# Pass 2 start-up: zeroing of the `tile_0` buffers moved to the Vector engine, and the first tile fill of image 0 split into two parts

A Trainium2 kernel in raw Bass, reviewed for correctness before it was run.

## The reference

~~~python
import numpy as np
import jax
import jax.numpy as jnp
def _softmax(x, axis=-1):
    return jax.nn.softmax(x, axis=axis)
def _gelu(x):
    return jax.nn.gelu(x, approximate=True)
def _silu(x):
    return jax.nn.silu(x)
def _sigmoid(x):
    return jax.nn.sigmoid(x)
def _layernorm(x, axis=-1, eps=1e-5):
    m = jnp.mean(x, axis=axis, keepdims=True)
    v = jnp.var(x, axis=axis, keepdims=True)
    return (x - m) / jnp.sqrt(v + eps)
def _scatter_add(tgt, idx, src, axis=0):
    return tgt.at[idx].add(src)
def _segment_sum(src, seg, n):
    return jax.ops.segment_sum(src, seg, n)
kernel_name = 'mk_conv_preact_d2_conv_nhwc64_85dc10'
def setup_inputs(seed: int = 0):
    np.random.seed(seed)
    _w = jnp.asarray
    def _rec_inputs():
        import jax
        import jax.numpy as jnp
        _gk = jax.random.key(seed)
        x = -0.000125 + 0.9999 * jax.random.normal(jax.random.fold_in(_gk, 1), (8, 256, 256, 64), jnp.float32)
        return x
    x = _rec_inputs()
    def _L0_conv_setup():
        import jax, jax.numpy as jnp
        import numpy as np
        MODES = 16
        DIMS = 2
        WIDTH = 64
        key = jax.random.key(seed)
        k1, k2, k3, k4 = jax.random.split(key, 4)
        scale = 1.0 / (np.sqrt(2.0) * WIDTH * WIDTH)
        bound = np.sqrt(1.0 / WIDTH)
        x = jax.random.normal(k1, (8, 256, 256, WIDTH), dtype=jnp.float32)
        conv = scale * jax.random.normal(k2, (2, MODES, MODES, WIDTH, WIDTH), dtype=jnp.float32)
        skip_kernel = jax.random.uniform(k3, (WIDTH, WIDTH), minval=-bound, maxval=bound, dtype=jnp.float32)
        skip_bias = jax.random.uniform(k4, (WIDTH,), minval=-bound, maxval=bound, dtype=jnp.float32)
        return {'x': x, 'conv': conv, 'skip_kernel': skip_kernel, 'skip_bias': skip_bias}
    _L0_conv_all = _L0_conv_setup()
    _L0_conv_in = {k: v for k, v in _L0_conv_all.items() if k in ('conv', 'skip_kernel', 'skip_bias', )}
    del _L0_conv_all
    def _L1_conv_setup():
        import jax, jax.numpy as jnp
        import numpy as np
        def _complex_matmul_2d(a, w):
            wr, wi = (w[..., 0], w[..., 1])
            ar, ai = (jnp.real(a), jnp.imag(a))
            out_r = jnp.einsum('bixy,ioxy->boxy', ar, wr) - jnp.einsum('bixy,ioxy->boxy', ai, wi)
            out_i = jnp.einsum('bixy,ioxy->boxy', ai, wr) + jnp.einsum('bixy,ioxy->boxy', ar, wi)
            return out_r + 1j * out_i
        key = jax.random.key(seed)
        ks = jax.random.split(key, 5)
        B, M, N, C, NM = (16, 256, 256, 64, 32)
        x = jax.random.normal(ks[0], (B, M, N, C), dtype=jnp.float32)
        fw_scale = 1.0 / (C * C) ** 0.5 * 0.5
        fw1 = jax.random.normal(ks[1], (C, C, NM, NM, 2), dtype=jnp.float32) * fw_scale
        fw2 = jax.random.normal(ks[2], (C, C, NM, NM, 2), dtype=jnp.float32) * fw_scale
        W = jax.random.normal(ks[3], (C, C), dtype=jnp.float32) * (1.0 / C ** 0.5)
        b = jnp.zeros((C,), dtype=jnp.float32)
        return {'x': x, 'fw1': fw1, 'fw2': fw2, 'W': W, 'b': b}
    _L1_conv_all = _L1_conv_setup()
    _L1_conv_in = {k: v for k, v in _L1_conv_all.items() if k in ('fw1', 'fw2', 'W', 'b', )}
    del _L1_conv_all
    return {
        "x": x,
        "L0_conv_conv": _L0_conv_in["conv"],
        "L0_conv_skip_kernel": _L0_conv_in["skip_kernel"],
        "L0_conv_skip_bias": _L0_conv_in["skip_bias"],
        "L1_conv_fw1": _L1_conv_in["fw1"],
        "L1_conv_fw2": _L1_conv_in["fw2"],
        "L1_conv_W": _L1_conv_in["W"],
        "L1_conv_b": _L1_conv_in["b"],
    }
def reference(x, L0_conv_conv, L0_conv_skip_kernel, L0_conv_skip_bias, L1_conv_fw1, L1_conv_fw2, L1_conv_W, L1_conv_b):
    import jax
    import jax.numpy as jnp
    def _L0_conv_ref(x, conv, skip_kernel, skip_bias):
        import jax, jax.numpy as jnp
        import numpy as np
        MODES = 16
        DIMS = 2
        WIDTH = 64
        spatial = x.shape[-DIMS - 1:-1]
        w = conv[0] + 1j * conv[1]
        x_ft = jnp.fft.rfftn(x, axes=(-3, -2))
        x_ft_trunc = x_ft[..., :MODES, :MODES, :]
        out_trunc = jnp.einsum('bxyi,xyio->bxyo', x_ft_trunc, w)
        out_ft = jnp.zeros(x_ft.shape[:-1] + (WIDTH,), dtype=x_ft.dtype)
        out_ft = out_ft.at[..., :MODES, :MODES, :].set(out_trunc)
        spectral = jnp.fft.irfftn(out_ft, s=spatial, axes=(-3, -2))
        skip = x @ skip_kernel + skip_bias
        return spectral + skip
    def _L1_conv_ref(x, fw1, fw2, W, b):
        import jax, jax.numpy as jnp
        import numpy as np
        def _complex_matmul_2d(a, w):
            wr, wi = (w[..., 0], w[..., 1])
            ar, ai = (jnp.real(a), jnp.imag(a))
            out_r = jnp.einsum('bixy,ioxy->boxy', ar, wr) - jnp.einsum('bixy,ioxy->boxy', ai, wi)
            out_i = jnp.einsum('bixy,ioxy->boxy', ai, wr) + jnp.einsum('bixy,ioxy->boxy', ar, wi)
            return out_r + 1j * out_i
        B, M, N, C = x.shape
        nm = fw1.shape[2]
        O = fw1.shape[1]
        xt = jnp.transpose(x, (0, 3, 1, 2))
        scale_fwd = jnp.sqrt(jnp.asarray(M * N, dtype=jnp.float32))
        x_ft = jnp.fft.rfft2(xt, s=(M, N)) / scale_fwd
        a = x_ft[:, :, :nm, :nm]
        blk1 = _complex_matmul_2d(a, fw1)
        blk2 = _complex_matmul_2d(a, fw2)
        out_ft = jnp.zeros((B, O, N, M // 2 + 1), dtype=x_ft.dtype)
        out_ft = out_ft.at[:, :, :nm, :nm].set(blk1)
        out_ft = out_ft.at[:, :, N - nm:, :nm].set(blk2)
        out = jnp.fft.irfft2(out_ft, s=(N, M))
        scale_bwd = jnp.sqrt(jnp.asarray(N * (M // 2 + 1), dtype=jnp.float32))
        out = out / scale_bwd
        out = jnp.transpose(out, (0, 2, 3, 1))
        res = out @ W + b
        return jax.nn.relu(res + out)
    def _gn(v, G=32, eps=1e-5):
        B_, H_, W_, C_ = v.shape
        g = v.reshape(B_, H_, W_, G, C_ // G)
        m = jnp.mean(g, axis=(1, 2, 4), keepdims=True)
        s = jnp.var(g, axis=(1, 2, 4), keepdims=True)
        return ((g - m) / jnp.sqrt(s + eps)).reshape(v.shape)
    def _ln_c(v, eps=1e-6):
        m = jnp.mean(v, axis=-1, keepdims=True)
        s = jnp.var(v, axis=-1, keepdims=True)
        return (v - m) / jnp.sqrt(s + eps)
    def _ln_t(v, eps=1e-5):
        m = jnp.mean(v, axis=-1, keepdims=True)
        s = jnp.var(v, axis=-1, keepdims=True)
        return (v - m) / jnp.sqrt(s + eps)
    def _to_tokens(v):
        B_, H_, W_, C_ = v.shape
        return v.reshape(B_, H_ * W_, C_)
    def _from_tokens(t, like):
        return t.reshape(like.shape)
    x = x + _L0_conv_ref(_gn(x), L0_conv_conv, L0_conv_skip_kernel, L0_conv_skip_bias)
    x = x + _L1_conv_ref(_gn(x), L1_conv_fw1, L1_conv_fw2, L1_conv_W, L1_conv_b)
    return x
_drawn_inputs = setup_inputs
def setup_inputs(seed=0):
    import zlib
    import numpy as np
    out = dict(_drawn_inputs(seed))
    spreads = {'L1_conv_b': (0.0, 0.1)}
    factors = {'L0_conv_conv': 200.0, 'L1_conv_fw1': 200.0, 'L1_conv_fw2': 200.0, 'L1_conv_W': 200.0}
    for name, (base, spread) in spreads.items():
        noise = np.random.default_rng([zlib.crc32(name.encode()), seed]).standard_normal(out[name].shape)
        drawn = base * np.exp(spread * noise) if base else spread * noise
        out[name] = jnp.asarray(drawn.astype(out[name].dtype))
    for name, factor in factors.items():
        out[name] = (out[name] * factor).astype(out[name].dtype)
    return out
~~~

## The kernel before

This version passed the check below.

Parts that the change does not touch are left out, as marked.

~~~python
from contextlib import ExitStack
import numpy as np
import concourse.bass as bass
from concourse import mybir
F32 = mybir.dt.float32
F16 = mybir.dt.float16
ALU = mybir.AluOpType
ACT = mybir.ActivationFunctionType
AX = mybir.AxisListType
N = 256
C = 64
P = 128
HALVES = N // P
K0 = 16
K1 = 32
EPS = 1e-5
CW = 16
QUADS = 4
ROW_W = 8
TURN_C = 4
COLUMN_K = 8
KC = 4
OH = C // 2
class Memory:
    def __init__(self, nc):
        self.nc, self.stack = nc, ExitStack()
    def sb(self, name, shape, dt=F32):
        return self.stack.enter_context(self.nc.sbuf_tensor(name, shape, dt))
    def ps(self, name, shape, dt=F32):
        return self.stack.enter_context(self.nc.psum_tensor(name, shape, dt))
    def sem(self, name):
        return self.stack.enter_context(self.nc.semaphore(name))
# ... lines 33 to 36 left out
def pass_1(nc, B, x, modes, lent, gram, constants, rows_dft, cols_dft, eye):
    with Memory(nc) as m:
# ... lines 39 to 63 left out
        STEPS = P // CW
        HALF_STEPS = 2 * STEPS
        TURN_STEPS = C // (2 * TURN_C)
# ... lines 67 to 73 left out
        LAST = B - 1
# ... lines 75 to 81 left out
        def _(sp):
            with sp.Fori(0, B) as b:
                for t in range(STEPS):
                    for i in range(QUADS):
                        hh, blk = divmod(i, 2)
                        sp.wait_ge(low, (b * STEPS + t) * QUADS + i + 1)
                        sp.dma_start(
                            stage[t % 2][i][:, :, :],
# ... lines 90 to 94 left out
        def _(act):
            def split(b, t, i):
                act.wait_ge(landed[t % 2][i], 16 * (b * (STEPS // 2) + t // 2 + 1))
                if i == 0:
                    act.wait_ge(parts_used, b * STEPS + t + 1)
                nc.scalar.activation(parts[t % 2][:, i, :, 0:C], stage[t % 2][i][:, :, :], ACT.Copy).then_inc(high, 1)
            def take_rows(b, parity, t, lag):
                act.wait_ge(rows_ready, 2 * (b * STEPS + t) + 1)
# ... lines 103 to 150 left out
        def _(dve):
# ... lines 152 to 161 left out
            def split(b, t, i):
                dve.wait_ge(high, (b * STEPS + t) * QUADS + i + 1)
                v = parts[t % 2]
                nc.vector.tensor_tensor(v[:, i, :, C:2 * C], stage[t % 2][i][:, :, :], v[:, i, :, 0:C],
                                        ALU.subtract).then_inc(low, 1)
            def take_rows(b, parity, t, lag):
                dve.wait_ge(rows_ready, 2 * (b * STEPS + t) + 2)
# ... lines 169 to 221 left out
        @block.gpsimd
        def _(pool):
            for n, (dst, src) in enumerate(constants):
                pool.dma_start(dst, src).then_inc(constants_landed if n else rows_dft_landed, 16)
            pool.wait_ge(constants_landed, 16 * (len(constants) - 1))
        @block.tensor
        def _(pe):
            def row_products(b, t, half):
# ... lines 230 to 232 left out
                for hh in range(HALVES):
                    if half == 0:
                        pe.wait_ge(low, (b * STEPS + t) * QUADS + 2 * (hh + 1) + 2 * QUADS)
                    for p, q in ((0, 0), (0, 1), (1, 0)):
                        for blk in range(2):
# ... lines 238 to 314 left out
def norm_0(nc, B, gram, apply, planes_d, x1, fw, fw_first, fw_second, landed, w):
    MODES = K0 * K0
    MC = 64
    MB = 32
    XB = 8
    KH = K0 // 2
    with Memory(nc) as m:
# ... lines 322 to 330 left out
        A = m.sb("A", [P, B, C])
# ... lines 332 to 336 left out
        S = m.sb("S", [P, 2, KH, B, K0])
# ... lines 338 to 383 left out
        BANKS = MODES // MB
        PIECES = 2 * B
# ... lines 386 to 415 left out
        @block.gpsimd
        def _(pool):
            for d, other in ((0, 1), (1, 0)):
                nc.gpsimd.memset(both[d * C:(d + 1) * C, :, :, other, :], 0.0).then_inc(both_zeroed, 1)
            for d, other in ((slice(0, C), 1), (slice(C, P), 0)):
                nc.gpsimd.memset(apply[d, :, :, :, other], 0.0).then_inc(zeroed, 1)
            pool.wait_ge(rstd_ready, 1)
            for q in range(2):
                dst, src, scale = input_modes(1, 1, q)
                for k in range(KH):
                    nc.gpsimd.tensor_tensor(dst[:, k], src[:, k], scale.unsqueeze(1).to_broadcast([C, K0, B]),
                                            ALU.mult).then_inc(input_pool, 1)
            pool.wait_ge(zeroed, 2)
            pool.wait_ge(both_ready, 4)
            for d in range(2):
                half = slice(d * C, (d + 1) * C)
                for part in range(2):
                    nc.gpsimd.tensor_copy(apply[half, :, part, :, d], both[half, part, :, d, :]).then_inc(apply_ready, 1)
            pool.wait_ge(apply_ready, 4)
            for t in range(6):
                pool.wait_ge(plane_taken, 2 * (t + 1))
                high, low = plane_slots(t)
                nc.gpsimd.tensor_tensor(low, planes[t % 2][:, :, :], high, ALU.subtract).then_inc(plane_split, 1)
                plane = t // 2
                if t % 2 == 1:
                    pool.wait_ge(plane_split, t + 1)
                    for first, row, g in {0: ((0, 0, 0),), 1: ((1, K0, 0), (0, 0, 1)), 2: ((1, K0, 1),)}[plane]:
                        for part in range(2):
# ... lines 444 to 447 left out
        def _(act):
            for n in range(2):
                act.wait_ge(var_ready, n + 1)
                nc.scalar.activation(std[:, :], var[:, :], ACT.Sqrt).then_inc(std_ready, 1)
                if n == 1:
# ... lines 453 to 458 left out
                    break
                def high(t):
                    nc.scalar.activation(xm_parts[t % 2][:, 0, :], piece(t), ACT.Copy, scale=1 / 16).then_inc(xm_high, 1)
                high(0)
# ... lines 463 to 487 left out
        def _(dve):
# ... lines 489 to 574 left out
            step(nc.vector.tensor_copy(S_weighted[:, :, :, :, 0], S[:, :, :, :, 0]))
            step(nc.vector.tensor_scalar(flat(S_real), flat(S_weighted), 0.5, None, ALU.mult))
            nc.vector.tensor_copy(S_real[0:C, 0, 0, :, 0], S[0:C, 0, 0, :, 0])
            step(nc.vector.memset(S_real[0:C, 1, 0, :, 0], 0.0))
# ... lines 579 to 595 left out
            for d in range(2):
                nc.vector.tensor_scalar(sums[d * C:(d + 1) * C, 0, :], x1[0:C, :, 0, 0, 0], 1 / N, None,
                                        ALU.mult).then_inc(sums_ready, 1)
            nc.vector.tensor_scalar(sums[:, 1, :], cross_sum[:, :], 2 / N / N, None, ALU.mult).then_inc(sums_ready, 1)
            norm(1)
            nc.vector.scalar_tensor_tensor(out=x1[0:C, :, 0, 0, 0], in0=means[0:C, 0, :], scalar=float(-N),
                                           in1=x1[0:C, :, 0, 0, 0], op0=ALU.mult, op1=ALU.add).then_inc(centered, 1)
            dve.wait_ge(centered, 1)
            for b in range(5):
                v = x1[:, b, :, :, :].rearrange("p x r y -> p (x r y)")
                nc.vector.tensor_scalar(v, v, rstd[:, b:b + 1], None, ALU.mult).then_inc(x1_ready[0], 1)
        @block.tensor
        def _(pe):
# ... lines 609 to 660 left out
            for t in range(6):
# ... lines 662 to 669 left out
                for x in range(XB):
                    half = slice(q * C, (q + 1) * C)
                    last = nc.tensor.matmul(ps_plane[t % 2][0:B * K0, x, :],
                                            S[half, r, x, :, :].rearrange("c b y -> c (b y)"), w["eye"][half, half],
# ... lines 674 to 678 left out
ROWS = ROWS_1 + 2 * K0 - 1
S1 = slice(2, P, 4)
C1_AGAIN = slice(3, P, 4)
C0 = slice(0, P, 8)
S0 = slice(1, P - 8, 8)
C1_FIRST = P - 7
def spread(j, n):
    return slice(j, j + 8 * (n - 1) + 1, 8)
PARTS_IN = 8
def relay_part(copy, D, by_channel, n):
    part = slice(n * C // PARTS_IN, (n + 1) * C // PARTS_IN)
    v = by_channel[:, part, :]
    for dst, src in ((v[:, :, S1], D[:, SIN_1:ROWS_1, part]), (v[:, :, C1_AGAIN], D[:, COS_1 + 1:SIN_1, part]),
                     (v[:, :, C0], D[:, COS_0:SIN_0, part]), (v[:, :, S0], D[:, SIN_0:ROWS, part])):
        copy(dst, src.rearrange("p k c -> p c k"))
    copy(v[:, :, C1_FIRST], D[:, COS_1, part])
    return copy(v.rearrange("p c (a e) -> p c a e", e=8)[:, :, :, 4:6],
                D[:, COS_1 + 1:SIN_1, part].rearrange("p (a e) c -> p c a e", e=2))
PROJECT_SCALE = 1.0 / (N * float(np.sqrt(np.float32(N * (N // 2 + 1)))))
def mix_project(nc, B, x1, fw, weights, landed, planes_1, w):
    SL = 2
    MG = K1 // 4
    R = 2 * 2 * B
    PASSES = C // OH
    CHUNKS_1 = K1 // KC
    CHUNK_STEPS = PASSES * KC
    STEPS = CHUNKS_1 * CHUNK_STEPS
    LOADS = CHUNKS_1 * PASSES
    BANKS = 4
    FLUSH = 8
    HB = B // 2
# ... lines 710 to 719 left out
    def turn_at(step):
        chunk, s = divmod(step - KC - 1, CHUNK_STEPS)
        return chunk * KC + s if 0 <= chunk < CHUNKS_1 and s < KC else None
    def project_at(step):
        chunk, s = divmod(step - KC - 2, CHUNK_STEPS)
        if not 0 <= chunk < CHUNKS_1:
            return []
        return [k for k, at in ((chunk * KC, 0), (chunk * KC + 2, 2), (chunk * KC + 1, 3), (chunk * KC + 3, 4),
                                (K1 if chunk == CHUNKS_1 - 1 else None, 4)) if at == s and k is not None]
    order = [k for step in range(STEPS + 8) for k in project_at(step)]
    number = {k: n for n, k in enumerate(order)}
# ... lines 731 to 737 left out
    with Memory(nc) as m:
        blocks = [m.sb(f"blocks{i}", [P, 2, 2, B, K1]) for i in range(KC)]
        mixed = [m.sb(f"mixed{i}", [P, MG, 2, C]) for i in range(KC)]
        T = [m.sb(f"mix_turned{i}", [P, 2, 2, B, K1]) for i in range(KC + 1)]
# ... lines 742 to 774 left out
        def row_pieces(blk, h):
            first, end = rows_of(blk)[0], rows_of(blk)[-1] + 1
            if h == 0:
                return slice(COS_1 + first, COS_1 + end), slice(0, end - first)
            skip = 1 if first == 0 else 0
            return slice(SIN_1 + first + skip - 1, SIN_1 + end - 1), slice(skip, end - first)
        def store(eng, blk, h, signal):
            eng.wait_ge(out_high, rows_done(blk))
            eng.wait_ge(out_low, rows_done(blk))
            rows, places = row_pieces(blk, h)
            for q in range(2):
                for bh in range(2):
                    eng.dma_start(planes_1[bh, :, q, :, rows, :].rearrange("p g k c -> p g (k c)"),
                                  out[blk % 2][:, q, bh, :, h, places, :].rearrange("p g k c -> p g (k c)")
                                  ).then_inc(signal[blk % 2], 16)
        def stores_of(i):
            return 64 * len([blk for blk in range(K1 // FLUSH + 1) if blk % 2 == i])
        @block.sync
        def _(sp):
# ... lines 794 to 798 left out
            for i in range(2):
                sp.wait_ge(stored[i], stores_of(i))
        @block.gpsimd
        def _(pool):
            def place(slot):
                f = slot % KC % 2
                half = slice(f * C, (f + 1) * C)
                if slot >= KC:
                    pool.wait_ge(ready, slot // KC * CHUNK_STEPS - KC + slot % KC + 1)
                nc.gpsimd.tensor_copy(blocks[slot % KC][half, f, :, :, :].rearrange("p r b y -> p b r y"),
                                      x1[half, :, x_of(f, slot) // 2, :, :]).then_inc(placed_pool, 1)
            for i in range(KC):
                place(i)
                nc.gpsimd.memset(blocks[i][0:C, 1, :, :, :], 0.0).then_inc(zeroed_pool, 1)
            for slot in range(KC, K1):
                place(slot)
        @block.scalar
        def _(act):
# ... lines 817 to 837 left out
            for step in range(STEPS + 8):
# ... lines 839 to 842 left out
                slot = turn_at(step)
                if slot is not None:
                    take_turn(slot)
                if step % KC == KC - 1 and step // KC + SL < LOADS:
# ... lines 847 to 850 left out
        def _(dve):
            def place(slot):
                f = 1 - slot % KC % 2
                src = slice((1 - f) * C, (2 - f) * C)
                nc.vector.tensor_copy(blocks[slot % KC][f * C:(f + 1) * C, f, :, :, :].rearrange("p r b y -> p b r y"),
                                      x1[src, :, x_of(f, slot) // 2, :, :]).then_inc(placed_dve, 1)
            def take_low(k):
                blk, at = divmod(k, FLUSH)
# ... lines 859 to 878 left out
            for d in range(2):
                half = slice(d * C, (d + 1) * C)
                nc.vector.tensor_tensor(W_eye[half, :], w["W"][half, :], w["eye"][half, half], ALU.add).then_inc(table_cleared, 1)
            nc.vector.memset(table[:, :, :, :, :, :], 0.0).then_inc(table_cleared, 1)
            nc.vector.memset(first_y[:, :], 0.0).then_inc(table_cleared, 1)
            dve.wait_ge(table_cleared, 4)
            for f in range(2):
                for r in range(2):
                    for part in range(2):
                        for h in range(2):
                            half, g = slice(part * C, (part + 1) * C), (r + part + h) % 2
                            minus = (r, part) == (1, 1) if h == 0 else ((r, part) == (0, 0)) != (f == 1)
                            nc.vector.tensor_scalar(table[half, f, r, g, h, :], W_eye[half, :], -1.0 if minus else 1.0, None,
                                                    ALU.mult).then_inc(table_ready, 1)
            nc.vector.memset(first_y[:, 0::K1], 1.0).then_inc(table_ready, 1)
            nc.vector.tensor_scalar(bias_n[:, :], w["bias"][:, :], N / PROJECT_SCALE, None, ALU.mult).then_inc(table_ready, 1)
            for step in range(STEPS + 8):
                for k in project_at(step):
# ... lines 897 to 900 left out
        def _(pe):
# ... lines 902 to 936 left out
                if n == 0:
                    pe.wait_ge(table_ready, 18)
                if n >= 2:
                    pe.wait_ge(out_low, n - 1)
                for bh in range(2):
                    pairs = [(f, r) for f in terms(k) for r in range(2)]
                    for f, r in pairs:
                        last = nc.tensor.matmul(
                            ps_out[n % 2][:, bh, :, :, :].rearrange("p g h c -> p (g h c)"),
                            turned(slot_of(f, k))[:, f, r, bh * HB:(bh + 1) * HB, :].rearrange("p b y -> p (b y)"),
                            table[:, f, r, :, :, :].rearrange("p g h c -> p (g h c)"), start=((f, r) == pairs[0]),
                            stop=((f, r) == pairs[-1] and k > 0))
                    if k == 0:
                        last = nc.tensor.matmul(ps_out[n % 2][:, bh, 0, 0, :], first_y[0:1, :], bias_n[0:1, :],
                                                start=False, stop=True)
                last.then_inc(out_ready, 1)
            for step in range(STEPS + 8):
                for k in project_at(step):
                    project(k)
                slot = turn_at(step)
                if slot is not None:
                    turn(slot)
                if step < STEPS:
                    mix(step)
WB = 128
BLOCKS = N // WB
COPIES = 7
W2 = 32
UW = 8
UNITS = W2 // UW
CHUNKS = HALVES * N // W2
U = CHUNKS * UNITS
UB = U // BLOCKS
X_SLOTS = 4
Y_SLOTS = 4
GC = 4
GROUPS_2 = C // GC
LAST_TABLES = ("eye", "waves_w", "waves_h1", "waves_h0")
TURN_GROUPS = 2
FIRST_PARTS = {"dve": (0, 2, 4, 6), "act": (1, 5), "pool": (3, 7)}
PARTS_2 = GROUPS_2 // TURN_GROUPS
TILE_SHAPE = [P, WB // UW, C, UW]
def pass_2(nc, B, x, y, apply, planes_0, planes_1, w):
    with Memory(nc) as m:
        high_tile = [m.sb(f"high_tile{t}", TILE_SHAPE, F16) for t in range(BLOCKS)]
        low_tile = [m.sb(f"low_tile{t}", TILE_SHAPE, F16) for t in range(BLOCKS)]
        tile_0 = [m.sb(f"tile_0{t}", TILE_SHAPE, F16) for t in range(BLOCKS)]
        x_in = [m.sb(f"x_in{i}", [P, W2, C]) for i in range(X_SLOTS)]
        D = m.sb("planes_in", [P, ROWS, C], F16)
        by_channel = m.sb("by_channel", [P, C, P], F16)
        turned = [m.sb(f"x_turned{i}", [P, 2, UW // 2, P], F16) for i in range(2)]
        relu = [m.sb(f"relu{i}", [P, UW, C]) for i in range(2)]
        y_out = [m.sb(f"y_out{i}", [P, W2, C]) for i in range(Y_SLOTS)]
        ps_col = [m.ps(f"ps_col{i}", [P, WB // UW, GC, UW]) for i in range(2)]
        ps_turn = [m.ps(f"ps_xt{i}", [P, UW // 2, P]) for i in range(2)]
        ps_y = [m.ps(f"ps_y{i}", [P, C, UW]) for i in range(2)]
        ps_wave = [m.ps(f"ps_wave{i}", [P, C, UW]) for i in range(2)]
        tiles_cleared = m.sem("tiles_cleared")
        planes_cleared = m.sem("planes_cleared")
        planes_landed = m.sem("planes_landed")
        first_turned = {eng: m.sem(f"first_planes_turned_{eng}") for eng in FIRST_PARTS}
        planes_turned = m.sem("planes_turned")
        col_ready = m.sem("col_ready")
        col_high = m.sem("col_high")
        col_taken = m.sem("col_taken")
        tiles_filled = m.sem("tiles_filled")
        x_landed = [m.sem(f"x_landed{i}") for i in range(X_SLOTS)]
        turn_ready = m.sem("x_turn_ready")
        turn_high = m.sem("x_turn_high")
        turn_split = m.sem("x_turn_split")
        wave_ready = m.sem("wave_ready")
        relu_ready = m.sem("relu_ready")
        y_ready = m.sem("y_ready")
        y_done = m.sem("y_done")
        y_stored = [m.sem(f"y_stored{i}") for i in range(Y_SLOTS)]
        block = m.stack.enter_context(nc.Block())
        def chunk_at(ch):
            return ch // HALVES, ch % HALVES
        def group_of(u):
            t, g = divmod(u, UB)
            return (t == 1, 1 - t, g) if g < GROUPS_2 else None
        def group_number(b, t, g):
            return (b * BLOCKS + t) * GROUPS_2 + g
        @block.sync
        def _(sp):
            def load(b, ch):
                wq, hh = chunk_at(ch)
                sp.wait_ge(turn_ready, (b * CHUNKS + ch + 1) * UNITS)
                sp.dma_start(x_in[ch % X_SLOTS][:, :, :],
                             x[bass.ds(b, 1), hh * P:(hh + 1) * P, wq * W2:(wq + 1) * W2, :]
                             .rearrange("o h w c -> h (o w) c")).then_inc(x_landed[ch % X_SLOTS], 16)
            def image(b, last):
                for ch in range(CHUNKS):
# ... lines 1030 to 1034 left out
                    if ch + X_SLOTS < CHUNKS:
                        load(b, ch + X_SLOTS)
                    elif not last:
                        load(b + 1, ch + X_SLOTS - CHUNKS)
            for i in range(Y_SLOTS):
                sp.sem_inc(y_stored[i], 1)
            sp.wait_ge(planes_landed, 32)
            for n in range(X_SLOTS):
                load(0, n)
            for b in range(B):
                image(b, b == B - 1)
            for i in range(Y_SLOTS):
                sp.wait_ge(y_stored[i], 16 * B * CHUNKS // Y_SLOTS + 1)
        def columns_of(v, g):
            return v[:, :, g * GC:(g + 1) * GC, :].rearrange("p k c w -> p k (c w)")
        def column_bank(b, t, g):
            if (b, t) == (0, 0) and g % 4 >= 2:
                return ps_wave[g % 2][:, :, :].rearrange("p (k c) w -> p k c w", c=GC)
            return ps_col[g % 2]
        @block.gpsimd
        def _(pool):
            def load_planes(b):
                if b == 1:
                    for eng, mine in FIRST_PARTS.items():
                        pool.wait_ge(first_turned[eng], len(mine))
                elif b > 1:
                    pool.wait_ge(planes_turned, PARTS_2 * (b - 1))
                bh, at = b // 4, b % 4 * K1
                pool.dma_start(D[:, 0:ROWS_1, :].rearrange("p k c -> p (k c)"),
                             planes_1[bh, at:at + K1].rearrange("y q g k c -> (y q g) (k c)")).then_inc(planes_landed, 16)
                pool.dma_start(D[0:4 * K0, ROWS_1:, :].rearrange("p k c -> p (k c)"),
                             planes_0[b].rearrange("y q g k c -> (y q g) (k c)")).then_inc(planes_landed, 16)
            def fill_tiles(b, t):
                pool.wait_ge(col_taken, group_number(b, t, GROUPS_2 - 1) + 3)
                high, low, zero = high_tile[t], low_tile[t], tile_0[t]
                for dst, src in ((low[C1_AGAIN], high[S1]),
                                 (zero[spread(0, K0)], high[C0]), (zero[spread(1, K0 - 1)], high[S0]),
                                 (zero[spread(2, K0)], low[C0]), (zero[spread(3, K0 - 1)], low[S0]),
                                 (zero[spread(4, K0 - 1)], high[spread(8, K0 - 1)]), (zero[spread(5, K0 - 1)], high[S0])):
                    pool.dma_start(dst, src).then_inc(tiles_filled, 16)
            load_planes(0)
            nc.gpsimd.memset(tile_0[0][:, :, :, :], 0.0).then_inc(tiles_cleared, 1)
            pool.wait_ge(planes_cleared, 1)
            pool.wait_ge(planes_landed, 32)
            for n in FIRST_PARTS["pool"]:
                relay_part(nc.gpsimd.tensor_copy, D, by_channel, n).then_inc(first_turned["pool"], 1)
            nc.gpsimd.memset(tile_0[1][:, :, :, :], 0.0).then_inc(tiles_cleared, 1)
            pool.wait_ge(tiles_cleared, BLOCKS)
            fill_tiles(0, 0)
            for b in range(1, B):
                fill_tiles(b - 1, 1)
                load_planes(b)
                pool.wait_ge(planes_landed, 32 * (b + 1))
                pool.wait_ge(col_ready, group_number(b - 1, BLOCKS - 1, GROUPS_2 - 1) + 1)
                for n in range(PARTS_2):
                    relay_part(nc.gpsimd.tensor_copy, D, by_channel, n).then_inc(planes_turned, 1)
                fill_tiles(b, 0)
            fill_tiles(B - 1, 1)
        @block.scalar
        def _(act):
            def columns(b, t, g):
                act.wait_ge(col_ready, group_number(b, t, g) + 1)
                nc.scalar.activation(columns_of(high_tile[t], g),
                                     column_bank(b, t, g)[:, :, :, :].rearrange("p k c w -> p k (c w)"), ACT.Copy, scale=1 / 16).then_inc(col_high, 1)
            def split(b, u):
                act.wait_ge(turn_ready, b * U + u + 1 + X_SLOTS * UNITS)
                act.wait_ge(y_ready, b * U + u + 1)
                nc.scalar.activation(turned[u % 2][:, 0, :, :], ps_turn[u % 2][:, :, :], ACT.Copy).then_inc(turn_high, 1)
            def image(b, last):
                for u in range(U):
                    if u + 1 < U:
                        split(b, u + 1)
                    elif not last:
                        split(b + 1, 0)
                    act.wait_ge(wave_ready, b * U + u + 1)
                    act.wait_ge(y_done, b * U + u + 1)
                    nc.scalar.activation(relu[u % 2][:, :, :], ps_wave[u % 2][:, :, :].rearrange("p c w -> p w c"), ACT.Relu,
                                         scale=1 / 16).then_inc(relu_ready, 1)
                    if group_of(u):
                        ahead, t, g = group_of(u)
                        if not ahead:
                            columns(b, t, g)
                        elif not last:
                            columns(b + 1, t, g)
            def copy(dst, src):
                return nc.scalar.activation(dst, src, ACT.Copy)
            act.sem_inc(relu_ready, 2)
            act.wait_ge(planes_cleared, 1)
# ... lines 1123 to 1131 left out
        def _(dve):
# ... lines 1133 to 1135 left out
            def columns(b, t, g):
                dve.wait_ge(col_high, group_number(b, t, g) + 1)
                nc.vector.scalar_tensor_tensor(out=columns_of(low_tile[t], g), in0=column_bank(b, t, g)[:, :, :, :].rearrange("p k c w -> p k (c w)"),
                                               scalar=1 / 16, in1=columns_of(high_tile[t], g),
                                               op0=ALU.mult, op1=ALU.subtract).then_inc(col_taken, 1)
            def split(b, u):
                dve.wait_ge(turn_high, b * U + u + 1)
                v = turned[u % 2]
                nc.vector.tensor_tensor(v[:, 1, :, :], ps_turn[u % 2][:, :, :], v[:, 0, :, :],
                                        ALU.subtract).then_inc(turn_split, 1)
            def image(b, last):
                for u in range(U):
                    if u + 1 < U:
                        split(b, u + 1)
                    elif not last:
                        split(b + 1, 0)
                    ch, j = divmod(u, UNITS)
                    if group_of(u):
                        ahead, t, g = group_of(u)
                        if not ahead:
                            columns(b, t, g)
                        elif not last:
                            columns(b + 1, t, g)
                    if j == 0:
                        dve.wait_ge(y_stored[ch % Y_SLOTS], b * (16 * CHUNKS // Y_SLOTS) + 16 * (ch // Y_SLOTS) + 1)
                    dve.wait_ge(relu_ready, b * U + u + 3)
                    dve.wait_ge(y_ready, b * U + u + 3)
                    nc.vector.scalar_tensor_tensor(out=y_out[ch % Y_SLOTS][:, j * UW:(j + 1) * UW, :],
                                                   in0=ps_y[u % 2][:, :, :].rearrange("p c w -> p w c"), scalar=1 / 16,
                                                   in1=relu[u % 2][:, :, :],
                                                   op0=ALU.mult, op1=ALU.add).then_inc(y_done, 1)
            nc.vector.memset(D[4 * K0:, ROWS_1:, :], 0.0).then_inc(planes_cleared, 1)
            dve.wait_ge(planes_cleared, 1)
            dve.wait_ge(planes_landed, 32)
            for g in range(GROUPS_2):
                for n in {0: (0, 2), 2: (4,), 6: (6,)}.get(g, ()):
                    relay_part(nc.vector.tensor_copy, D, by_channel, n).then_inc(first_turned["dve"], 1)
                columns(0, 0, g)
            split(0, 0)
            for b in range(B):
                image(b, b == B - 1)
        @block.tensor
        def _(pe):
            pe.sem_inc(turn_ready, X_SLOTS * UNITS)
            pe.sem_inc(y_ready, 2)
            def turn(b, u):
                ch, j = divmod(u, UNITS)
                if j == 0:
                    pe.wait_ge(x_landed[ch % X_SLOTS], 16 * (b * (CHUNKS // X_SLOTS) + ch // X_SLOTS + 1))
                pe.wait_ge(turn_split, b * U + u + 1)
                for k in range(UW // 2):
                    at = j * UW + 2 * k
                    last = nc.tensor.transpose(ps_turn[u % 2][:, k, :], x_in[ch % X_SLOTS][:, at:at + 2, :]
                                               .rearrange("p w c -> p (w c)"), w["eye"][:, :])
                last.then_inc(turn_ready, 1)
            def columns(b, t, g):
                if (b, t) != (0, 0):
                    pe.wait_ge(col_taken, group_number(b, t, g) + 1)
                elif g >= 4:
                    pe.wait_ge(col_taken, g - 1)
                if t == 0 and g % TURN_GROUPS == 0:
                    n = g // TURN_GROUPS
                    if b == 0:
                        for eng, mine in FIRST_PARTS.items():
                            if n in mine:
                                pe.wait_ge(first_turned[eng], mine.index(n) + 1)
                    else:
                        pe.wait_ge(planes_turned, PARTS_2 * (b - 1) + n + 1)
                for c in range(GC):
                    for q in range(2):
                        last = nc.tensor.matmul(column_bank(b, t, g)[:, :, c, :], by_channel[:, g * GC + c, :],
                                                w["waves_w"][:, q, t * WB:(t + 1) * WB], start=(q == 0), stop=(q == 1))
                last.then_inc(col_ready, 1)
            def image(b, last):
                for u in range(U):
                    ch, j = divmod(u, UNITS)
                    wq, hh = chunk_at(ch)
                    t = u // UB
                    w0 = wq * W2 + j * UW - t * WB
                    high, low, zero = (v[t][:, w0 // UW, :, :] for v in (high_tile, low_tile, tile_0))
                    if u + 1 < U:
                        turn(b, u + 1)
                    elif not last:
                        turn(b + 1, 0)
                    if u % UB == 0:
                        pe.wait_ge(tiles_filled, 16 * COPIES * (b * BLOCKS + t + 1))
                    pe.wait_ge(relu_ready, b * U + u + 1)
                    for q, v in enumerate((high, low)):
                        mm = nc.tensor.matmul(ps_wave[u % 2][:, :, :], w["waves_h1"][:, hh, q, :], v,
                                              start=(q == 0), stop=(q == 1))
                    mm.then_inc(wave_ready, 1)
                    pe.wait_ge(y_done, b * U + u + 1)
                    nc.tensor.matmul(ps_y[u % 2][:, :, :], w["waves_h0"][:, hh, :], zero, start=True, stop=False)
                    if group_of(u):
                        ahead, tt, g = group_of(u)
                        if not ahead:
                            columns(b, tt, g)
                        elif not last:
                            columns(b + 1, tt, g)
                    pe.wait_ge(turn_split, b * U + u + 3)
                    for k in range(UW // 2):
                        for n, (p, q) in enumerate(((0, 0), (0, 1), (1, 0))):
                            mm = nc.tensor.matmul(
                                ps_y[u % 2][:, :, 2 * k:2 * k + 2], turned[u % 2][:, p, k, :],
                                apply[:, bass.ds(b, 1), q, :, :].rearrange("p o c w -> p (o c) w"),
                                start=False, stop=(n == 2 and k == UW // 2 - 1))
                    mm.then_inc(y_ready, 1)
            for g in range(GROUPS_2):
                columns(0, 0, g)
            turn(0, 0)
            for b in range(B):
                image(b, b == B - 1)
def dft_constants():
# ... lines 1249 to 1251 left out
    def angle(n, k):
        return 2 * np.pi * ((n[:, None] * k[None, :]) % N) / N
    t = {}
    n = np.arange(N)
    a = angle(n, np.arange(K1))
    cos, sin = np.cos(a), np.sin(a)
    e = np.concatenate([cos, -sin], 1)
    t["rows_dft"] = parts(e.reshape(HALVES, P, 2 * K1).transpose(1, 0, 2))
    e = np.stack([np.concatenate([cos, -sin], 1), np.concatenate([sin, cos], 1)], 1)
    t["cols_dft"] = e.reshape(HALVES, P, 2, 2 * K1).transpose(1, 0, 2, 3).astype(np.float32)
    a = angle(np.arange(K1), n)
    weight = np.where(np.arange(K1) > 0, 2.0, 1.0)[:, None]
    e = np.concatenate([weight * np.cos(a), -weight * np.sin(a)], 0)
    t["waves_w"] = parts(np.stack([e, e], 0).reshape(2, 2, K1, N).transpose(2, 0, 1, 3).reshape(P, N))
    k = np.arange(K1 + 1)
    a = angle(k, n).reshape(K1 + 1, HALVES, P)
    rows = parts(np.concatenate([np.cos(a), -np.sin(a[1:])], 0))
    high, low = rows[:, :, 0], rows[:, :, 1]
    e = np.zeros((P, HALVES, 2, P), np.float16)
    e[C1_FIRST] = high[COS_1][:, None]
    e.reshape(P // 8, 8, HALVES, 2, P)[:, 4:6] = high[COS_1 + 1:SIN_1].reshape(P // 8, 2, HALVES, 1, P)
    e[S1] = high[SIN_1:][:, :, None]
    e[C1_AGAIN, :, 0], e[C1_AGAIN, :, 1] = low[COS_1 + 1:SIN_1], low[SIN_1:]
    t["waves_h1"] = e
    high, low = (np.concatenate([v[:K0], v[SIN_1:SIN_1 + K0 - 1]], 0) for v in (high, low))
    e = np.zeros((P, HALVES, P), np.float16)
    for j in (0, 2):
        e[spread(j, K0)], e[spread(j + 1, K0 - 1)] = high[:K0], high[K0:]
    e[spread(4, K0 - 1)], e[spread(5, K0 - 1)] = low[1:K0], low[K0:]
    t["waves_h0"] = e
    eye = np.eye(P, dtype=np.float32)
# ... lines 1283 to 1285 left out
    c = np.arange(P)
    same = (c[:, None] % C == c[None, :] % C)
    t["sum_parts"] = np.stack([same, 2 * same], 1).astype(np.float32)
    t["pair_mean"] = (((c[:, None] % C // 2) == (c[None, :] % C) // 2) * 0.25).astype(np.float32)
    return t
def two_fourier_layers(nc, x, conv, skip_kernel, skip_bias, fw1, fw2, W, bias, y, tables):
    B = x.shape[0]
    scratch = {}
    for name, shape, dt in (("planes_0", (B, K0, 2, 2, ROWS - ROWS_1, C), F16),
                            ("planes_1", (2, P, 2, 2, ROWS_1, C), F16)):
        scratch[name] = nc.dram_tensor(name, shape, dt, kind="Internal").ap()
# ... lines 1297 to 1324 left out
def kernel(x, L0_conv_conv, L0_conv_skip_kernel, L0_conv_skip_bias, L1_conv_fw1, L1_conv_fw2, L1_conv_W, L1_conv_b):
# ... lines 1326 to 1331 left out
    def take(name, a, kind="ExternalInput"):
        a = np.ascontiguousarray(a)
        arrays[name] = a
        return nc.dram_tensor(name, a.shape, mybir.dt.from_np(a.dtype), kind=kind).ap()
    args = [take(f"in_{name}", a) for name, a in given.items()]
    tables = {name: take(f"table_{name}", a) for name, a in dft_constants().items()}
    y = nc.dram_tensor("out_y", np.shape(x), F32, kind="ExternalOutput").ap()
# ... lines 1339 to 1341 left out
~~~

## The change

The change shortens the wait before the first output unit of pass 2. The two `tile_0` clears move from the GpSimd queue to the Vector engine, so GpSimd reaches its relay parts and tile copies sooner. The first fill of block 0 is split: the seven copies for units 0 to 3 go out first and signal `first_filled`, and the seven for units 4 to 15 signal `tiles_filled` as before. TensorE starts image 0 on `first_filled` and waits for the rest only at the first unit that needs it.

~~~diff
--- before.py
+++ after.py
@@ -960,8 +960,9 @@
                     mix(step)
 WB = 128
 BLOCKS = N // WB
 COPIES = 7
+FIRST_UNITS = 4
 W2 = 32
 UW = 8
 UNITS = W2 // UW
 CHUNKS = HALVES * N // W2
@@ -998,8 +999,9 @@
         planes_turned = m.sem("planes_turned")
         col_ready = m.sem("col_ready")
         col_high = m.sem("col_high")
         col_taken = m.sem("col_taken")
+        first_filled = m.sem("first_tiles_filled")
         tiles_filled = m.sem("tiles_filled")
         x_landed = [m.sem(f"x_landed{i}") for i in range(X_SLOTS)]
         turn_ready = m.sem("x_turn_ready")
         turn_high = m.sem("x_turn_high")
@@ -1063,25 +1065,24 @@
                 pool.dma_start(D[:, 0:ROWS_1, :].rearrange("p k c -> p (k c)"),
                              planes_1[bh, at:at + K1].rearrange("y q g k c -> (y q g) (k c)")).then_inc(planes_landed, 16)
                 pool.dma_start(D[0:4 * K0, ROWS_1:, :].rearrange("p k c -> p (k c)"),
                              planes_0[b].rearrange("y q g k c -> (y q g) (k c)")).then_inc(planes_landed, 16)
-            def fill_tiles(b, t):
+            def fill_tiles(b, t, units=slice(0, WB // UW), signal=None):
                 pool.wait_ge(col_taken, group_number(b, t, GROUPS_2 - 1) + 3)
-                high, low, zero = high_tile[t], low_tile[t], tile_0[t]
+                high, low, zero = (v[t][:, units, :, :] for v in (high_tile, low_tile, tile_0))
                 for dst, src in ((low[C1_AGAIN], high[S1]),
                                  (zero[spread(0, K0)], high[C0]), (zero[spread(1, K0 - 1)], high[S0]),
                                  (zero[spread(2, K0)], low[C0]), (zero[spread(3, K0 - 1)], low[S0]),
                                  (zero[spread(4, K0 - 1)], high[spread(8, K0 - 1)]), (zero[spread(5, K0 - 1)], high[S0])):
-                    pool.dma_start(dst, src).then_inc(tiles_filled, 16)
+                    pool.dma_start(dst, src).then_inc(signal or tiles_filled, 16)
             load_planes(0)
-            nc.gpsimd.memset(tile_0[0][:, :, :, :], 0.0).then_inc(tiles_cleared, 1)
             pool.wait_ge(planes_cleared, 1)
             pool.wait_ge(planes_landed, 32)
             for n in FIRST_PARTS["pool"]:
                 relay_part(nc.gpsimd.tensor_copy, D, by_channel, n).then_inc(first_turned["pool"], 1)
-            nc.gpsimd.memset(tile_0[1][:, :, :, :], 0.0).then_inc(tiles_cleared, 1)
             pool.wait_ge(tiles_cleared, BLOCKS)
-            fill_tiles(0, 0)
+            fill_tiles(0, 0, slice(0, FIRST_UNITS), first_filled)
+            fill_tiles(0, 0, slice(FIRST_UNITS, WB // UW))
             for b in range(1, B):
                 fill_tiles(b - 1, 1)
                 load_planes(b)
                 pool.wait_ge(planes_landed, 32 * (b + 1))
@@ -1164,8 +1165,10 @@
                                                    in0=ps_y[u % 2][:, :, :].rearrange("p c w -> p w c"), scalar=1 / 16,
                                                    in1=relu[u % 2][:, :, :],
                                                    op0=ALU.mult, op1=ALU.add).then_inc(y_done, 1)
             nc.vector.memset(D[4 * K0:, ROWS_1:, :], 0.0).then_inc(planes_cleared, 1)
+            nc.vector.memset(tile_0[0][:, :, :, :], 0.0).then_inc(tiles_cleared, 1)
+            nc.vector.memset(tile_0[1][:, :, :, :], 0.0).then_inc(tiles_cleared, 1)
             dve.wait_ge(planes_cleared, 1)
             dve.wait_ge(planes_landed, 32)
             for g in range(GROUPS_2):
                 for n in {0: (0, 2), 2: (4,), 6: (6,)}.get(g, ()):
@@ -1216,9 +1219,11 @@
                     if u + 1 < U:
                         turn(b, u + 1)
                     elif not last:
                         turn(b + 1, 0)
-                    if u % UB == 0:
+                    if (b, u) == (0, 0):
+                        pe.wait_ge(first_filled, 16 * COPIES)
+                    elif u % UB == 0 or (b, u) == (0, HALVES * FIRST_UNITS):
                         pe.wait_ge(tiles_filled, 16 * COPIES * (b * BLOCKS + t + 1))
                     pe.wait_ge(relu_ready, b * U + u + 1)
                     for q, v in enumerate((high, low)):
                         mm = nc.tensor.matmul(ps_wave[u % 2][:, :, :], w["waves_h1"][:, hh, q, :], v,
~~~

## The check

The check is the build for the chip, then a run in the instruction-level simulator with its race detector on. The run must end, and the outputs must be finite and agree with the reference within bounds. The ways it can end:

A. it passes
B. a data race: two accesses to the same memory (SBUF, PSUM or DRAM) that nothing orders, a PSUM bank conflict among them
C. a semaphore race: a wait that different increments can meet, or an increment or clear that is not ordered with a wait and can change what the wait sees
D. deadlock or hang: instructions wait on each other for ever, whether the build finds the cycle, the simulator stops, or the run times out
E. NaN or inf turns up in an output or on the way
F. wrong values: finite, but they differ from the reference by more than the check allows
G. a read of memory that was never written or still holds another tile's data, or an access out of bounds
H. the build refuses the kernel: no space, an operand or instruction that the hardware rules do not allow, or a check of the builder such as low-precision accumulation
I. the chip stops the program with an error

## The review, before the run

**Which units TensorE reads before the second wait.** The unit index is `w0 // UW` with `w0 = wq * W2 + j * UW - t * WB`.
- For u = 0..3, wq = 0 and hh = 0, so the units are 0..3. For u = 4..7, hh = 1 and the units are 0..3 again.
- u = 8 is the first step with wq = 1, and it reads unit 4.
- `HALVES * FIRST_UNITS` is 8, so the wait sits exactly at the first unit outside the early slice.

**Counts.**
- `first_filled` receives 7 × 16 = 112, and the wait is `16 * COPIES` = 112.
- `tiles_filled` receives 112 from the second part. At (0, 8), t = 0 and the wait is 112.
- At u = 32 the wait is 224, met by `fill_tiles(0, 1)`. At image 1, u = 0 it is 336. Later values are unchanged because the early part never touches `tiles_filled`.

**Could other increments satisfy the wait at u = 8?** `fill_tiles(0, 1)` also increments `tiles_filled`, but it waits for `col_taken` of 31 + 3 = 34. That needs `columns(0, 1, 15)`, which TensorE issues at u = 15, after it has passed u = 8. The 112 can come only from the second part.

**Tile memory during overlap.** While TensorE reads units 0..3 (bytes 0..4095 of each partition), the second part reads and writes units 4..15 (bytes 4096..16383). These are disjoint in the free dimension. `by_channel` already has engines writing some channel ranges while TensorE reads others, so slice-level separation is an established pattern here. Columns computed at u = 0..7 go to `high_tile[1]` and `low_tile[1]`, not to block 0.

**Reuse of block 0.** `columns(1, 0, g)` rewrites `high_tile[0]` from u = 32. TensorE has by then waited on both semaphores, and its `col_ready` carries that order to ScalarE and VectorE. The next `fill_tiles(1, 0)` is ordered through `col_taken`.

**Clearing.** The Vector memsets cover both whole `tile_0` buffers. GpSimd still has `pool.wait_ge(tiles_cleared, BLOCKS)` before any copy, and both increments now come from VectorE. TensorE's reads of partitions that no copy fills follow through `tiles_cleared`, then the DMA, then `first_filled` or `tiles_filled`. No partition is left unwritten. The first memset in VectorE's order is still the one for `planes_cleared`, so the relay waits keep their meaning.

**PSUM.** `columns(0, 0, g)` borrows the `ps_wave` banks. The old wait at u = 0 implied that all sixteen groups had been taken. `first_filled` implies it too, since the early fill also waits for `col_taken` of 15 + 3 = 18.

**Deadlock.** The Vector memsets wait on nothing new. GpSimd issues both parts before it waits for 34. Steps u = 0..7 need nothing from GpSimd beyond the early part. No cycle appears.

**Shapes and build.**
- `v[t][:, units, :, :]` stays four-dimensional, and `low[C1_AGAIN]` then steps only dim 0. Both sides of each copy have the same unit count.
- Rows are 4096 or 12288 contiguous bytes, against 16384 before.
- Partial indexing and stepped slicing of an access pattern occur elsewhere, as in `planes_0[b]` and `v[:, :, S1]`.
- One more semaphore is needed. Pass 2 uses about thirty, and the Trainium skill's overview gives 256 per core.
- `signal or tiles_filled` relies on a semaphore handle being truthy. A false one would leave `first_filled` at zero and hang TensorE, but nothing suggests that.

**Numerics.** The copied values, matmul order and scales are unchanged.

**Least trusted place.** The concurrent second part of `fill_tiles(0, 0)` beside TensorE's reads of the same three tensors deserves the least trust. It is safe as long as accesses are compared by byte range, and the ranges do not meet.

A 0.91, B 0.03, C 0.015, D 0.015, E 0.003, F 0.01, G 0.007, H 0.008, I 0.002.

Forecast: A

## The result

The version passed the check.

## An earlier try

An earlier version of this change failed with a semaphore race:

~~~text
SemaphoreRace: PE (I-17900) waits for semaphore $190 tiles_filled >= 112, which can be met by Pool (I-10393) (incremented it to 16), Pool (I-10394) (incremented it to 32), Pool (I-10395) (incremented it to 48), Pool (I-10396) (incremented it to 64), Pool (I-10397) (incremented it to 80), Pool (I-10398) (incremented it to 96), Pool (I-10399) (incremented it to 112) and also by Pool (I-10398) (incremented it to 96), Pool (I-10399) (incremented it to 112), Pool (I-10401) (incremented it to 128), Pool (I-10402) (incremented it to 144), Pool (I-10403) (incremented it to 160), Pool (I-10404) (incremented it to 176), Pool (I-10405) (incremented it to 192): on hardware the wait may pass after either.
~~~

From that version to this one:

~~~diff
--- before.py
+++ after.py
@@ -994,18 +994,19 @@
         ps_wave = [m.ps(f"ps_wave{i}", [P, C, UW]) for i in range(2)]
         tiles_cleared = m.sem("tiles_cleared")
         planes_cleared = m.sem("planes_cleared")
         planes_landed = m.sem("planes_landed")
         first_turned = {eng: m.sem(f"first_planes_turned_{eng}") for eng in FIRST_PARTS}
         planes_turned = m.sem("planes_turned")
         col_ready = m.sem("col_ready")
         col_high = m.sem("col_high")
         col_taken = m.sem("col_taken")
+        first_filled = m.sem("first_tiles_filled")
         tiles_filled = m.sem("tiles_filled")
         x_landed = [m.sem(f"x_landed{i}") for i in range(X_SLOTS)]
         turn_ready = m.sem("x_turn_ready")
         turn_high = m.sem("x_turn_high")
         turn_split = m.sem("x_turn_split")
         wave_ready = m.sem("wave_ready")
         relu_ready = m.sem("relu_ready")
         y_ready = m.sem("y_ready")
         y_done = m.sem("y_done")
@@ -1059,33 +1060,33 @@
                     for eng, mine in FIRST_PARTS.items():
                         pool.wait_ge(first_turned[eng], len(mine))
                 elif b > 1:
                     pool.wait_ge(planes_turned, PARTS_2 * (b - 1))
                 bh, at = b // 4, b % 4 * K1
                 pool.dma_start(D[:, 0:ROWS_1, :].rearrange("p k c -> p (k c)"),
                              planes_1[bh, at:at + K1].rearrange("y q g k c -> (y q g) (k c)")).then_inc(planes_landed, 16)
                 pool.dma_start(D[0:4 * K0, ROWS_1:, :].rearrange("p k c -> p (k c)"),
                              planes_0[b].rearrange("y q g k c -> (y q g) (k c)")).then_inc(planes_landed, 16)
-            def fill_tiles(b, t, units=slice(0, WB // UW)):
+            def fill_tiles(b, t, units=slice(0, WB // UW), signal=None):
                 pool.wait_ge(col_taken, group_number(b, t, GROUPS_2 - 1) + 3)
                 high, low, zero = (v[t][:, units, :, :] for v in (high_tile, low_tile, tile_0))
                 for dst, src in ((low[C1_AGAIN], high[S1]),
                                  (zero[spread(0, K0)], high[C0]), (zero[spread(1, K0 - 1)], high[S0]),
                                  (zero[spread(2, K0)], low[C0]), (zero[spread(3, K0 - 1)], low[S0]),
                                  (zero[spread(4, K0 - 1)], high[spread(8, K0 - 1)]), (zero[spread(5, K0 - 1)], high[S0])):
-                    pool.dma_start(dst, src).then_inc(tiles_filled, 16)
+                    pool.dma_start(dst, src).then_inc(signal or tiles_filled, 16)
             load_planes(0)
             pool.wait_ge(planes_cleared, 1)
             pool.wait_ge(planes_landed, 32)
             for n in FIRST_PARTS["pool"]:
                 relay_part(nc.gpsimd.tensor_copy, D, by_channel, n).then_inc(first_turned["pool"], 1)
             pool.wait_ge(tiles_cleared, BLOCKS)
-            fill_tiles(0, 0, slice(0, FIRST_UNITS))
+            fill_tiles(0, 0, slice(0, FIRST_UNITS), first_filled)
             fill_tiles(0, 0, slice(FIRST_UNITS, WB // UW))
             for b in range(1, B):
                 fill_tiles(b - 1, 1)
                 load_planes(b)
                 pool.wait_ge(planes_landed, 32 * (b + 1))
                 pool.wait_ge(col_ready, group_number(b - 1, BLOCKS - 1, GROUPS_2 - 1) + 1)
                 for n in range(PARTS_2):
                     relay_part(nc.gpsimd.tensor_copy, D, by_channel, n).then_inc(planes_turned, 1)
                 fill_tiles(b, 0)
@@ -1214,21 +1215,21 @@
                     wq, hh = chunk_at(ch)
                     t = u // UB
                     w0 = wq * W2 + j * UW - t * WB
                     high, low, zero = (v[t][:, w0 // UW, :, :] for v in (high_tile, low_tile, tile_0))
                     if u + 1 < U:
                         turn(b, u + 1)
                     elif not last:
                         turn(b + 1, 0)
                     if (b, u) == (0, 0):
-                        pe.wait_ge(tiles_filled, 16 * COPIES)
+                        pe.wait_ge(first_filled, 16 * COPIES)
                     elif u % UB == 0 or (b, u) == (0, HALVES * FIRST_UNITS):
-                        pe.wait_ge(tiles_filled, 16 * COPIES * (b * BLOCKS + t + 2))
+                        pe.wait_ge(tiles_filled, 16 * COPIES * (b * BLOCKS + t + 1))
                     pe.wait_ge(relu_ready, b * U + u + 1)
                     for q, v in enumerate((high, low)):
                         mm = nc.tensor.matmul(ps_wave[u % 2][:, :, :], w["waves_h1"][:, hh, q, :], v,
                                               start=(q == 0), stop=(q == 1))
                     mm.then_inc(wave_ready, 1)
                     pe.wait_ge(y_done, b * U + u + 1)
                     nc.tensor.matmul(ps_y[u % 2][:, :, :], w["waves_h0"][:, hh, :], zero, start=True, stop=False)
                     if group_of(u):
                         ahead, tt, g = group_of(u)
~~~

## Which parts matter

Each of these was run through the same check:

- the change without its part at lines 1074 to 1076 (from `pool.dma_start(dst, src).then_inc(tiles_filled, 16)`) of the kernel before: failed with a data race ("RaceCondition: Single-core race (core 0) / WRITE(tile_00) without proper synchronization with prior op WRITE(tile_00) which is DVE instruction #728, but this WRITE is only synchronized with DVE instructions through #726. / Prior Instruction I-14509 : DVE Memset out=[dt.uint32@tile_00_set:[[4096, 128], [1, 4096]]] mode=Const constant=0  update:S[tiles_cleared]++1")
- the change without its part at lines 1081 to 1083 (from `nc.gpsimd.memset(tile_0[1][:, :, :, :], 0.0).then_inc(tiles_cleared, 1`) of the kernel before: failed with a data race ("RaceCondition: Single-core race (core 0) / WRITE(tile_01) without proper synchronization with prior op WRITE(tile_01) which is DVE instruction #729, but this WRITE is only synchronized with DVE instructions through #727. / Prior Instruction I-14502 : DVE Memset out=[dt.uint32@tile_01_set:[[4096, 128], [1, 4096]]] mode=Const constant=0  update:S[tiles_cleared]++1")
- the change without its part at lines 1168 to 1220 (from `dve.wait_ge(planes_cleared, 1)`) of the kernel before: deadlocked ("DeadlockException: Deadlock detected! / simulate(): machine quiescent with 6 timeline(s) still parked — deadlock: /   core 0 I-10392: parked on SemWait { wait: SyncWait { sync_type: semaphore, id: 180, ant_name: Some("tiles_cleared"), wait_mode: sem_ge_imm, wait_value: Some(2), wait_reg: None }, receive_overhead_ns: 8 }")

## Why

The riskiest place is the split fill, because two groups of seven DMAs are now in flight together. They keep separate counts. `fill_tiles(0, 0, slice(0, FIRST_UNITS), first_filled)` adds 7 × 16 = 112 to `first_filled`. The second call adds 112 to `tiles_filled`. TensorE asks for exactly those totals: `pe.wait_ge(first_filled, 16 * COPIES)` at u = 0, and 112 of `tiles_filled` at u = 8.

The earlier try shows the slip. Both parts incremented `tiles_filled`, and the wait for 112 at u = 0 could be met by the first seven copies or by a mixture. The tool lists I-10398 to I-10399 and I-10401 to I-10405 as the second way. The Trainium skill's DMA page (DMA: Bandwidth & Descriptors) gives the reason: the SDMA engines finish independently and each posts its own increment. So a count of 112 across two sets in flight does not say which set has landed. That try's later waits were raised by one fill (`t + 2`); with its own semaphore for the early part they return to `t + 1`.

The wait at u = 8 is not exposed in the same way. The next user of `tiles_filled`, `fill_tiles(0, 1)`, first waits for `col_taken` of 31 + 3 = 34. That needs `columns(0, 1, 15)`, which TensorE issues at u = 15. In TensorE's program order u = 15 comes after the wait at u = 8.

Unit indices close the read side. For u = 0..3 and u = 4..7, `w0 // UW` runs over 0..3, and u = 8 reads unit 4. `(b, u) == (0, HALVES * FIRST_UNITS)` is u = 8. Units 0..3 are 4096 bytes of each partition, and the second part touches only the bytes after them. A threshold one unit late would let TensorE read unit 4 unordered (not run).

The clears moved engines, and `pool.wait_ge(tiles_cleared, BLOCKS)` now orders VectorE's memsets before Pool's copies. Three left-out runs bear on this.

- With Pool's memset of `tile_0[0]` kept beside VectorE's, the check reported two unordered writes of `tile_00`. The later write was synchronised with VectorE only through #726, and the memset is #728. That fits Pool's memset, which stands before `pool.wait_ge(planes_cleared, 1)`. This run also kept the old `.then_inc(tiles_filled, 16)`, so `first_filled` had no increment; the race was reported first.
- With Pool's memset of `tile_0[1]` kept, the figures are #727 and #729. That fits a memset standing after the `planes_cleared` wait, but tied to nothing later on VectorE. This run also lost the split, so `first_filled` had no increment at all; the race was reported first.
- With the block from 1168 to 1220 left out, VectorE's memsets were missing, and TensorE's waits were the old ones. In code order the waiter is Pool's `tiles_cleared` wait, after its relay parts and before the first fill. No holder exists, because nothing increments `tiles_cleared` any more. The tool shows a wait parked at `wait_value: Some(2)`.

The race message also shows the memset of `tile_00` as 4096 uint32 words on 128 partitions. That is the whole 16384-byte row, so no partition is left unwritten.

The evidence does not settle whether the start became faster, or what happens with another `FIRST_UNITS`. The starting value of `col_taken` lies in lines left out; an offset of 2 is inferred from `pe.wait_ge(col_taken, g - 1)`. The left-out runs bundle neighbouring edits, so none of them isolates the wait at u = 8.

## On a chip

The pass shows ordering and values in the simulator; it does not show that the start is shorter on a chip, and nothing shown measures that. By the Trainium skill's DMA page, a full semaphore total means the data has landed. The two new waits ask for full totals of their own sets, so the ordering argument should carry over, but no chip run is shown.

## The review in hindsight

The review was right. The deciding step was the question "Could other increments satisfy the wait at u = 8?", answered by placing `fill_tiles(0, 1)` behind `col_taken` of 34 and `columns(0, 1, 15)` at u = 15. The unit trace, which put the second wait exactly at u = 8, closed the read side.

It has one gap of emphasis, which did not affect the verdict on this version. It named the concurrent reads and copies of the same tensors as the least trusted place and gave B twice the chance of C. The earlier try failed as a semaphore race between the two parts of the fill. The review counted `first_filled` as 112 but never said why the two parts need separate semaphores, which is the point the design hangs on. The `.then_inc(signal or tiles_filled, 16)` line, with both calls issued and nothing waiting on DMA completion between them, showed it.

Its reading of the clears was sound. The left-out runs agree that Pool's own memsets had to go and that VectorE's had to supply both increments of `tiles_cleared`.

## What to carry to other kernels

When one batch of DMAs is split so that a consumer can start on the first part, give each part its own semaphore, or let the first land before the second is issued; a shared count can be met by a mixture. For every remaining wait on a shared semaphore, find the next batch that increments it and show that it cannot start before the wait has passed or the increments that the wait counts have landed. When a clear moves to another engine, remove the old one and recount the increments: a clear kept on both engines raced, and one dropped from both left a wait that nothing could meet.
